# A change to a kernel

A Trainium2 kernel in raw Bass. Each change is traced through the code before it is run; then its result is given, and at the end why.

## The inputs

From the reference program:

~~~python
kernel_name = 'mk_xattn_ffn_d1_seqx_r2_6088c4'
~~~

The reference program's inputs, by name, type and shape:

~~~text
x: float32 [2, 2048, 512]
ctx_1024: float32 [2, 128, 512]
mask_Bx1xSxS2_fk0: float32 [2, 1, 2048, 128]
L0_xattn_wq_w: float32 [512, 512]
L0_xattn_wq_b: float32 [512]
L0_xattn_wk_w: float32 [512, 512]
L0_xattn_wk_b: float32 [512]
L0_xattn_wv_w: float32 [512, 512]
L0_xattn_wv_b: float32 [512]
L0_xattn_wo_w: float32 [512, 512]
L0_xattn_wo_b: float32 [512]
L0_ffn_w_freq_real: float32 [512, 512]
L0_ffn_w_freq_imag: float32 [512, 512]
L0_ffn_bias: float32 [512]
~~~

## The kernel

This version passes the check below. Parts that the changes do not touch are left out, as marked.

~~~python
from contextlib import ExitStack
import concourse.bass as bass
from concourse import mybir
ALU = mybir.AluOpType
ACT = mybir.ActivationFunctionType
AX = mybir.AxisListType
F32 = mybir.dt.float32
F32R = mybir.dt.float32r
F16 = mybir.dt.float16
D = 512
NB = 2
S = 2048
KEYS = 128
# ... lines 14 to 37 stand in the diff
        mid = {
            0: [("WO", c - 2, 0)],
            1: [("WO", c - 2, 1)],
            2: [("FF", c - 3, 0)],
# ... lines 42 to 48 stand in the diff
        lates = list(range(base + len(mid), len(fills)))
        items = []
        if 0 <= v - 2 < NS:
# ... lines 52 to 55 left out
        if 0 <= v - 3 < NS:
            items += [("PV", v - 3)]
        items += [("G", n) for n in lates]
        slots[v] = (items, held, mids)
# ... lines 60 to 75 stand in the diff
        def sem(name):
            return stack.enter_context(nc.semaphore(name))
        base = 16512
        top = nc.sbuf_usable_end
        stack.enter_context(nc.sbuf_tensor("arena", [128, (top - base) // 4 - 16], F32))
        pos = [base]
        def sb(name, shape, dt, where=None):
            n = 2 if dt == F16 else 4
            for s in shape[1:]:
                n *= s
            n = (n + 31) // 32 * 32
            a = pos[0] if where is None else where
            if where is None:
                pos[0] += n
# ... lines 90 to 154 stand in the diff
        A, PB, CX, G = bank[0:2], bank[2:4], bank[4], bank[5:8]
        d_x = [sem(f"d_x{i}") for i in range(NX)]
        d_m = [sem(f"d_m{i}") for i in range(NM)]
        d_q = [sem(f"d_q{i}") for i in range(2)]
# ... lines 159 to 182 stand in the diff
        x_d = x.rearrange("b (c t p) d -> p (b c) t d", t=2, p=128)
        m_d = mask.rearrange("b o (c t p) k -> p (b o c) t k", t=2, p=128)
        o_d = out.rearrange("b (n p) d -> p (b n) d", p=128)
        def w_view(w):
            return w.rearrange("(k p) n -> p k n", p=128)
        block = stack.enter_context(nc.Block())
        @block.sync
        def _(sp):
            def load_x(c):
# ... lines 192 to 222 stand in the diff
                    sp.dma_start_transpose(dst[:, t], src[:, t]).then_inc(d_t2[t], 16)
            def store(c, t):
                n = tile_of(c, t)
                sp.wait_ge(g_free, at["FF", c, t] + 1)
# ... lines 227 to 278 stand in the diff
            for i in range(NO):
                sp.wait_ge(d_o[i], 16 * len(range(i, 2 * NC, NO)))
        @block.tensor
        def _(pe):
            def split_mm(o, pairs):
                mm = []
                for (h, l), (m, n) in pairs:
                    mm += [(h, m), (h, n), (l, m)]
                for i, (a, b) in enumerate(mm):
                    last = pe.matmul(o, a, b, start=(i == 0), stop=(i == len(mm) - 1))
                return last
            def full_mm(o, pairs):
# ... lines 291 to 296 stand in the diff
                o = G[n % 3]
                if n >= 3:
                    pe.wait_ge(g_free, n - 2)
                if kind == "CT":
                    if c == 0:
                        pe.wait_ge(d_eye, 16)
                        pe.wait_ge(d_cx, 16)
                    for k in range(4):
# ... lines 305 to 315 stand in the diff
                elif kind == "U":
                    pe.wait_ge(p_l, 6 if c < 2 else 12)
                    pe.wait_ge(d_tb, 16)
                    u, dt = divmod(c, 2)
                    pairs = []
                    for part in range(2):
                        for k in range(2):
                            lhs = lp[:, 4 * (2 * u + part), 256 * k + 128 * dt:256 * k + 128 * dt + 128]
                            pairs.append((lhs, tb[:, 2 * part + k, :]))
                    last = full_mm(o[:], pairs)
                elif kind == "M":
                    pe.wait_ge(g_free, at["U", 3] + 1)
# ... lines 328 to 338 stand in the diff
                    pe.wait_ge(p_cl, 4 * c + 4)
                    g = slice(128 * f, 128 * f + 128)
                    last = split_mm(o[:], [((ch[:, c % 2, k, g], cl[:, c % 2, k, g]), (woh[:, k, :], wol[:, k, :]))
                                           for k in range(4)])
                elif kind == "FF":
                    pe.wait_ge(g_free, at["M", 3] + 1)
                    pe.wait_ge(d_t2[f], 32 * (c + 1))
                    last = split_mm(o[:], [((x1h[:, f, k, :], x1l[:, f, k, :]), (mh[:, k, :], ml[:, k, :]))
                                           for k in range(4)])
                last.then_inc(g_done, 1)
# ... lines 349 to 356 stand in the diff
                    pe.wait_ge(tt_done, n - 1)
                for j in range(4):
                    last = pe.matmul(A[n % 2][:, 128 * j:128 * j + 128], qs[c % 2][0:96, g, j, 128 * t:128 * t + 128],
                                     ks[0:96, g, j, c // (NC // NB), :], start=True, stop=True)
                last.then_inc(sc_done, 1)
            def turn(s, f):
# ... lines 363 to 366 left out
                for i in range(2):
                    for t in range(2):
                        a = 256 * i + 128 * t
                        last = pe.transpose(PB[f][:, a:a + 128], zs[:, s % NZ, t, 2 * f + i, :], ident[:])
                last.then_inc(pt_done, 1)
            def weigh(s):
                c, g = divmod(s, 4)
                b = c // (NC // NB)
                pe.wait_ge(pt_copied, 2 * s + 2)
# ... lines 376 to 382 stand in the diff
                                 rzb[:, s % 2, 4 * t:4 * t + 4, :], ident[:])
                for j in range(4):
                    h = 32 * (4 * g + j)
                    last = pe.matmul(CX[32 * j:32 * j + 32, 0:256], vs[:, b, h:h + 32],
                                     pt[:, s % 2, j, :], start=True, stop=True)
                last.then_inc(pv_done, 1)
            for v in range(V0, V1):
                for item in slots[v][0]:
# ... lines 391 to 394 left out
                    elif item[0] == "PT":
                        turn(*item[1:])
                    else:
# ... lines 398 to 403 stand in the diff
                kind, c, *rest = fills[n]
                f = rest[0] if rest else 0
                src = G[n % 3]
                act.wait_ge(g_done, n + 1)
                if kind == "M":
# ... lines 409 to 437 stand in the diff
                for j in range(4):
                    z = zs[:, s % NZ, t, j, :]
                    i = 4 * t + j
                    last = act.activation(z, z, ACT.Exp, bias=nbias[:, s % 4, i:i + 1], scale=-NEG,
                                          accum_out=zsum[:, s % 4, i:i + 1])
                if t == 1:
                    last.then_inc(ex_done, 1)
            def copy_pt(s, f):
# ... lines 446 to 448 left out
                act.copy(pt[:, s % 2, 2 * f:2 * f + 2, :], PB[f][:]).then_inc(pt_copied, 1)
            def copy_rec(s):
                act.wait_ge(pv_done, s + 1)
                act.copy(rec[:, s % 2, :], CX[:, 256:512]).then_inc(rc_done, 1)
            def ctx_hi(s):
                c, g = divmod(s, 4)
                act.wait_ge(cn_done, s + 1)
                if g == 0 and c >= 2:
                    act.wait_ge(g_done, at["WO", c - 2, 1] + 1)
                act.copy(ch[:, c % 2, g, :], cn[:, s % 2, :]).then_inc(ch_done, 1)
            for v in range(V0, V1):
                c, r = divmod(v, 4)
                held, mids = slots[v][1:]
                if v == -9:
                    for i in range(2):
                        k = slice(2 * i, 2 * i + 2)
                        act.wait_ge(d_wq[i], 16)
                        act.activation(wqh[:, k], wqs[:, k], ACT.Identity, scale=SQ).then_inc(w_hi, 1)
                if v == 4:
                    act.wait_ge(d_wo, 16)
                    act.activation(woh[:], wos[:], ACT.Identity, scale=SO).then_inc(w_hi, 1)
# ... lines 470 to 482 left out
                if r == 1 and 0 <= c - 2 < NC:
                    norm_hi2(c - 2, 0)
# ... lines 485 to 492 stand in the diff
                kind, c, *rest = fills[n]
                f = rest[0] if rest else 0
                src = G[n % 3]
                if n in hi_count:
                    dve.wait_ge(g_hi, hi_count[n])
                else:
                    dve.wait_ge(g_done, n + 1)
                if kind == "CT":
                    last = dve.tensor_copy(cxt[:, c], src[:].rearrange("p (k n) -> p k n", k=4))
                elif kind == "V":
# ... lines 503 to 522 stand in the diff
                    if n1 >= NO:
                        dve.wait_ge(d_o[n1 % NO], 16 * (n1 // NO))
                    last = dve.scalar_tensor_tensor(out=x1[:, n1 % NO, :], in0=src[:], scalar=1.0 / SO,
                                                    in1=xs[:, c % NX, f, :], op0=ALU.mult, op1=ALU.add)
# ... lines 527 to 533 stand in the diff
                n = 2 * s + t
                c = s // 4
                dve.wait_ge(sc_done, n + 1)
                dve.wait_ge(p_ms, c + 1)
                if t == 0 and s >= NZ:
                    dve.wait_ge(pt_done, 2 * (s - NZ) + 2)
                dve.tensor_tensor(zs[:, s % NZ, t], A[n % 2][:].rearrange("p (h k) -> p h k", h=4),
                                  ms[:, c % NM, t, :].unsqueeze(1).broadcast_to([128, 4, KEYS]),
                                  ALU.mult).then_inc(tt_done, 1)
            def zero_to_neg(s):
                z = zs[:, s % NZ].rearrange("p t h k -> p (t h k)")
                dve.wait_ge(tt_done, 2 * s + 2)
                dve.scalar_tensor_tensor(out=z, in0=z, scalar=0.0, in1=z, op0=ALU.is_equal,
                                         op1=ALU.subtract).then_inc(eq_done, 1)
# ... lines 548 to 554 left out
            def ctx_norm(s):
                dve.wait_ge(rc_done, s + 1)
# ... lines 557 to 572 stand in the diff
            def mean1(c, t):
                n = tile_of(c, t)
                dve.wait_ge(s1_done, n + 1)
                dve.bn_aggr(ag1[:, c % 2, t, :], st1[:, t, :]).then_inc(a1_done, 1)
            def stats2(c, t):
# ... lines 578 to 584 stand in the diff
                dve.wait_ge(s2_done, n + 1)
                dve.bn_aggr(ag2[:, t, :], st2[:, t, :]).then_inc(a2_done, 1)
            for v in range(V0, V1):
                c, r = divmod(v, 4)
                held, mids = slots[v][1:]
                if v == -9:
                    for i in range(2):
                        k = slice(2 * i, 2 * i + 2)
                        dve.wait_ge(w_hi, i + 1)
                        dve.scalar_tensor_tensor(out=wql[:, k], in0=wqs[:, k], scalar=SQ, in1=wqh[:, k],
                                                 op0=ALU.mult, op1=ALU.subtract).then_inc(w_lo, 1)
# ... lines 596 to 598 left out
                if 0 <= v < NS:
                    zero_to_neg(v)
                if 0 <= v - 4 < NS:
# ... lines 602 to 611 stand in the diff
                tasks += [(stats1, mean1, a, t) for a in range(NC) for t in range(2) if stats_slot(a, t) == v]
                if r == 0 and 0 <= c - 2 < NC:
                    tasks.append((stats2, mean2, c - 2, 0))
                if r == 1 and 0 <= c - 2 < NC:
# ... lines 616 to 622 left out
                if v in (6, 7):
                    k = slice(2 * (v - 6), 2 * (v - 6) + 2)
                    dve.wait_ge(w_hi, 3)
                    dve.scalar_tensor_tensor(out=wol[:, k], in0=wos[:, k], scalar=SO, in1=woh[:, k],
                                             op0=ALU.mult, op1=ALU.subtract).then_inc(w_lo, 1)
        @block.gpsimd
        def _(pool):
            small = [0]
            def step(ins):
# ... lines 632 to 677 stand in the diff
                    pool.wait_ge(ex_done, s - 3)
                pool.tensor_scalar(nbias[:, s % 4, :], nmin[:, s % 4, :], NEG, None, ALU.mult).then_inc(p_nb, 1)
            def spread(s):
# ... lines 681 to 683 left out
                pool.tensor_copy(rzb[:, s % 2], rz[:, s % 4, :].unsqueeze(2).broadcast_to([128, 8, 32])).then_inc(p_rz, 1)
            def ctx_lo(s):
                c, g = divmod(s, 4)
                pool.wait_ge(ch_done, s + 1)
                pool.tensor_tensor(cl[:, c % 2, g, :], cn[:, s % 2, :], ch[:, c % 2, g, :],
                                   ALU.subtract).then_inc(p_cl, 1)
            def fold(q):
                o1, o2 = ((ALU.add, ALU.add), (ALU.subtract, ALU.add),
                          (ALU.add, ALU.subtract), (ALU.subtract, ALU.subtract))[q]
                pool.wait_ge(d_lp[q], 16)
                for i, (a, b, o) in enumerate(((0, 1, o1), (2, 3, o1), (0, 2, o2))):
                    if i == 2:
# ... lines 696 to 733 stand in the diff
    n = D // 2
    k = np.arange(n)
    p, q = k, (D - k) % D
# ... lines 737 to 748 left out
    a[:, 0], b[:, 0], c[:, 0], d[:, 0] = wi[p, n], wi[q, n], z[0], z[0]
    a[0, 0], b[0, 0] = wr[n, n], z[0, 0]
# ... lines 751 to 756 stand in the diff
    kj = np.outer(np.arange(n), np.arange(D)) % D
    c, s = np.cos(2 * np.pi * kj / D), np.sin(2 * np.pi * kj / D)
# ... lines 759 to 762 left out
def kernel(x, ctx_1024, mask_Bx1xSxS2_fk0, L0_xattn_wq_w, L0_xattn_wq_b, L0_xattn_wk_w, L0_xattn_wk_b,
           L0_xattn_wv_w, L0_xattn_wv_b, L0_xattn_wo_w, L0_xattn_wo_b, L0_ffn_w_freq_real,
           L0_ffn_w_freq_imag, L0_ffn_bias):
    import numpy as np
    import concourse.bacc as bacc
# ... lines 768 to 781 stand in the diff
    args.append(nc.dram_tensor("out_0", (NB, S, D), F32, kind="ExternalOutput").ap())
    build(nc, *args)
    r = run_bass_kernel_spmd(nc, [arrays], core_ids=[0])
    return r.results[0]["out_0"]
~~~

## The check

Each version is built for the chip and then run in the instruction-level simulator with its race detector on. The run must end, and the outputs must be finite and agree with the reference within bounds. A version can fail by a data race, a semaphore race, a deadlock, NaN or inf, wrong values, a read of memory that it has not written, or a refusal by the build. The simulator fills memory that was never written with NaN and refuses most reads of bytes that still belong to an earlier tile.

## Change 1, to the kernel above

~~~diff
--- before.py
+++ after.py
@@ -14,24 +14,32 @@
 CH = 256
 NC = NB * S // CH
 NS = 4 * NC
-V0, V1 = -16, NS + 16
+V0, V1 = -11, NS + 16
 NEG = 1e9
 MASK_SCALE = 1e-9 / 32.0 ** 0.5 / 8.0
 EPS = 1e-5
 NX = 7
-NM = 3
+NM = 4
+NT = 2
 NZ = 3
-NO = 6
+NO = 8
 SQ = 8.0
 SO = 16.0
 def plan():
     fills, slots, held = [], {}, []
     early = {
-        -10: [("CT", 0), ("CT", 1)],
+        -10: [("CT", 0)],
         -9: [("K", 0)],
-        -8: [("K", 1)],
-        -4: [("V", 0)], -3: [("V", 1)],
-        -2: [("U", 0)], 0: [("U", 1)], 1: [("U", 2)], 2: [("U", 3)], 3: [("M", 0)], 4: [("M", 1)], 5: [("M", 2)], 7: [("M", 3)],
+        -8: [("W1", 0), ("ST", 0)],
+        -7: [("Q", 0, 0), ("Q", 0, 1)],
+        -6: [("Q", 0, 2), ("Q", 0, 3)],
+        -5: [("ST", 1), ("V", 0)],
+        -4: [("Q", 1, 0), ("Q", 1, 1)],
+        -3: [("Q", 1, 2), ("Q", 1, 3)],
+        -2: [("ST", 2)],
+        0: [("CT", 1), ("K", 1)], 1: [("V", 1)],
+        3: [("U", 0)], 4: [("U", 1)], 5: [("U", 2)], 6: [("U", 3)],
+        7: [("M", 0)], 9: [("M", 1)], 10: [("M", 2)], 11: [("M", 3)],
     }
     for v in range(V0, V1):
         c, r = divmod(v, 4)
@@ -42,7 +50,7 @@
             3: [("FF", c - 3, 1)],
         }[r]
         mid = [f for f in mid if 0 <= f[1] < NC] + early.get(v, [])
-        late = [f for f in [("Q", c + 2, r)] if 0 <= f[1] < NC]
+        late = [f for f in [("Q", c + 2, r)] if 2 <= f[1] < NC]
         base = len(fills)
         fills += mid + late
         mids = list(range(base, base + len(mid)))
@@ -60,16 +68,16 @@
         held = lates
     return fills, slots
 def stats_slot(c, t):
-    return (-15, -8, -5)[c] if c < 3 else 4 * (c - 4) + 1 + t
-def norm_slot(c):
-    return (-14, -7, -4)[c] if c < 3 else 4 * (c - 4) + 3
-def lo_slot(c, t):
-    return (-13, -6, -3)[c] if c < 3 else 4 * (c - 3) + t
+    return (-10, -7, -4)[c] if c < 3 else 4 * (c - 4) + 2 + t
+def small_slot(c):
+    return (-9, -6, -3)[c] if c < 3 else 4 * (c - 3)
+def hi_slot(c):
+    return (-9, -6, -3)[c] if c < 3 else 4 * (c - 3)
+def lo_slot(c):
+    return (-8, -5, -2)[c] if c < 3 else 4 * (c - 3) + 3
 def bo_slot(c, t):
-    return (-10, -2, -1)[c] + t if c < 3 else 4 * (c - 3) + 2 * t
-def turn_slot(c):
-    return (-12, -5, -2)[c] if c < 3 else 4 * (c - 3) + 2
-def build(nc, x, ctx_in, mask, wq, bq, wk, bk, wv, bv, wo, bo, lparts, tables, bf, eye, out):
+    return c + 1 if c < 3 else 4 * (c - 3) + 2 if t == 0 else 4 * (c - 2)
+def build(nc, x, xt, ctx_in, mask, wq, bq, wk, bk, wv, bv, wo, bo, lparts, tables, bf, eye, sel, out):
     fills, slots = plan()
     at = {f: n for n, f in enumerate(fills)}
     with ExitStack() as stack:
@@ -90,65 +98,71 @@
             assert a + n <= top, (name, a + n, top)
             return nc.alloc_sbuf_tensor_at(name, shape, dt, offset=a), a
         xs, _ = sb("xs", [128, NX, 2, D], F32)
-        xn, _ = sb("xn", [128, 2, D], F32)
-        xnh, _ = sb("xnh", [128, 2, D], F16)
-        xnl, _ = sb("xnl", [128, 2, D], F16)
-        xth, _ = sb("xth", [128, 2, 2, 4, 128], F16)
-        xtl, _ = sb("xtl", [128, 2, 2, 4, 128], F16)
+        xtr, _ = sb("xtr", [128, NT, 4, CH], F32)
+        xth, _ = sb("xth", [128, 2, 4, CH], F16)
+        xtl, _ = sb("xtl", [128, 2, 4, CH], F16)
+        srow, _ = sb("srow", [128, 2, CH], F16)
+        wz, _ = sb("wz", [128, D], F16)
+        stok, _ = sb("stok", [128, 2, 2, 128], F32)
         wqh, _ = sb("wqh", [128, 4, D], F16)
         wql, _ = sb("wql", [128, 4, D], F16)
         woh, _ = sb("woh", [128, 4, D], F16)
         wol, _ = sb("wol", [128, 4, D], F16)
-        mh, _ = sb("mh", [128, 4, D], F16)
-        ml, _ = sb("ml", [128, 4, D], F16)
         qh, _ = sb("qh", [128, 2, 4, CH], F16)
         ql, _ = sb("ql", [128, 2, 4, CH], F16)
         qs0, _ = sb("qs0", [128, 4, 4, CH], F16)
-        qs1, a_qs1 = sb("qs1", [128, 4, 4, CH], F16)
+        qs1, _ = sb("qs1", [128, 4, 4, CH], F16)
         qs = [qs0, qs1]
         ks, _ = sb("ks", [128, 4, 4, NB, KEYS], F16)
         vs, _ = sb("vs", [128, NB, D], F32)
         ident, _ = sb("ident", [128, 128], F32)
         ms, _ = sb("ms", [128, NM, 2, KEYS], F32)
-        zs, a_zs = sb("zs", [128, NZ, 2, 4, KEYS], F32)
+        zs, _ = sb("zs", [128, NZ, 2, 4, KEYS], F32)
         pt, a_pt = sb("pt", [128, 2, 4, CH], F32)
-        rec, _ = sb("rec", [128, 2, CH], F32)
+        rec, a_rec = sb("rec", [128, 2, CH], F32)
         rzb, _ = sb("rzb", [128, 2, 8, 32], F32)
-        cn, _ = sb("cn", [128, 2, CH], F32)
+        cn, a_cn = sb("cn", [128, 2, CH], F32)
         ch, a_ch = sb("ch", [128, 2, 4, CH], F16)
-        cl, _ = sb("cl", [128, 2, 4, CH], F16)
-        x1, _ = sb("x1", [128, NO, D], F32)
-        x1n, _ = sb("x1n", [128, 2, D], F32)
+        cl, a_cl = sb("cl", [128, 2, 4, CH], F16)
+        x1, a_x1 = sb("x1", [128, NO, D], F32)
         x1nh, _ = sb("x1nh", [128, 2, D], F16)
         x1nl, _ = sb("x1nl", [128, 2, D], F16)
         x1h, _ = sb("x1h", [128, 2, 4, 128], F16)
         x1l, _ = sb("x1l", [128, 2, 4, 128], F16)
-        assert pos[0] == a_ch + 32768
+        mh, _ = sb("mh", [128, 4, D], F16)
+        ml, _ = sb("ml", [128, 4, D], F16)
+        assert pos[0] == a_x1 + 32768
         tb, _ = sb("tb", [128, 4, D], F32)
         bob, _ = sb("bob", [128, D], F32)
         bfb, _ = sb("bfb", [128, D], F32)
-        bqc, _ = sb("bqc", [128, 4], F32)
+        selt, _ = sb("selt", [128, 2, 128], F32)
         bkc, _ = sb("bkc", [128, 4], F32)
-        half, _ = sb("half", [128, 2], F32)
+        half, _ = sb("half", [128, 2, 2], F32)
         st1, _ = sb("st1", [128, 2, 6], F32)
         ag1, _ = sb("ag1", [128, 2, 2, 2], F32)
-        sm1, _ = sb("sm1", [128, 2, 3, 2], F32)
+        ve1, _ = sb("ve1", [128, 2], F32)
+        rs1, _ = sb("rs1", [128, 4, 2], F32)
+        h16, _ = sb("h16", [128, 2, 2], F16)
         st2, _ = sb("st2", [128, 2, 6], F32)
         ag2, _ = sb("ag2", [128, 2, 2], F32)
-        sm2, _ = sb("sm2", [128, 2, 4], F32)
+        ve2, _ = sb("ve2", [128, 2], F32)
+        rs2, _ = sb("rs2", [128, NO], F32)
+        stu, _ = sb("stu", [128, 6], F32)
+        agu, _ = sb("agu", [128, 2], F32)
         nmin, _ = sb("nmin", [128, 4, 8], F32)
         nbias, _ = sb("nbias", [128, 4, 8], F32)
         zsum, _ = sb("zsum", [128, 4, 8], F32)
         rz, _ = sb("rz", [128, 4, 8], F32)
         us, a_us = sb("us", [128, 4, D], F32)
         wvs, a_wv = sb("wvs", [128, 4, D], F32)
-        wks, _ = sb("wks", [128, 4, D], F32, a_zs)
-        cxs, _ = sb("cxs", [128, NB, D], F32, a_zs + 8192)
-        bvb, _ = sb("bvb", [128, D], F32, a_pt + 4096)
-        cxt, _ = sb("cxt", [128, NB, 4, KEYS], F32, a_pt)
-        kh, _ = sb("kh", [128, 4, NB, KEYS], F16, a_qs1)
-        kl, _ = sb("kl", [128, 4, NB, KEYS], F16, a_qs1 + 2048)
-        lp, _ = sb("lp", [128, 16, 512], F32, a_ch)
+        wks, _ = sb("wks", [128, 4, D], F32, a_pt)
+        cxs, _ = sb("cxs", [128, NB, D], F32, a_ch)
+        cxt, _ = sb("cxt", [128, NB, 4, KEYS], F32, a_cl)
+        bvb, _ = sb("bvb", [128, D], F32, a_cn)
+        bqb, _ = sb("bqb", [128, D], F32, a_rec)
+        kh, _ = sb("kh", [128, 4, NB, KEYS], F16)
+        kl, _ = sb("kl", [128, 4, NB, KEYS], F16)
+        lp, _ = sb("lp", [128, 16, 512], F32, a_x1)
         wqs, _ = sb("wqs", [128, 4, D], F32, a_us)
         wos, _ = sb("wos", [128, 4, D], F32, a_wv)
         bank = [stack.enter_context(nc.psum_tensor(f"bank{i}", [128, 512], F32)) for i in range(8)]
@@ -159,24 +173,25 @@
         d_o = [sem(f"d_o{i}") for i in range(NO)]
         d_eye, d_cx, d_wk, d_wv, d_wo, d_bb = (sem(f"d_{n}") for n in ("eye", "cx", "wk", "wv", "wo", "bb"))
         d_wq = [sem(f"d_wq{i}") for i in range(2)]
-        d_b, d_bv, d_tb, d_ks = (sem(f"d_{n}") for n in ("b", "bv", "tb", "ks"))
+        d_b, d_bv, d_tb, d_sel = (sem(f"d_{n}") for n in ("b", "bv", "tb", "sel"))
+        d_ks = [sem(f"d_ks{i}") for i in range(NB)]
+        d_xt = [sem(f"d_xt{i}") for i in range(NT)]
         d_lp = [sem(f"d_lp{i}") for i in range(4)]
-        d_t1 = [sem(f"d_t1{i}") for i in range(2)]
         d_t2 = [sem(f"d_t2{i}") for i in range(2)]
         g_done, sc_done, pt_done, pv_done = (sem(n) for n in ("g_done", "sc_done", "pt_done", "pv_done"))
         g_hi, ex_done, pt_copied, ch_done = (sem(n) for n in ("g_hi", "ex_done", "pt_copied", "ch_done"))
         w_hi, rc_done = sem("w_hi"), sem("rc_done")
-        h1_done, h2_done = sem("h1_done"), sem("h2_done")
+        h1_done, h2_done, st_done, wz_hi = (sem(n) for n in ("h1_done", "h2_done", "st_done", "wz_hi"))
         g_free, tt_done, eq_done, mn_done = (sem(n) for n in ("g_free", "tt_done", "eq_done", "mn_done"))
         rz_done, cn_done, s1_done, a1_done, s2_done, a2_done, w_lo = (
             sem(n) for n in ("rz_done", "cn_done", "s1_done", "a1_done", "s2_done", "a2_done", "w_lo"))
-        l2_done = sem("l2_done")
-        p_l1 = sem("p_l1")
-        p_const, p_ms, p_nb, p_cl, p_n1, p_xb, p_n2, p_x1b, p_sm, p_l, p_rz = (
-            sem(n) for n in ("p_const", "p_ms", "p_nb", "p_cl", "p_n1", "p_xb", "p_n2", "p_x1b", "p_sm", "p_l", "p_rz"))
+        u_done, wz_lo = sem("u_done"), sem("wz_lo")
+        p_l1, p_l2, p_zero = (sem(n) for n in ("p_l1", "p_l2", "p_zero"))
+        p_const, p_ms, p_nb, p_cl, p_st, p_xb, p_r2, p_x1b, p_sm, p_l, p_rz = (
+            sem(n) for n in ("p_const", "p_ms", "p_nb", "p_cl", "p_st", "p_xb", "p_r2", "p_x1b", "p_sm", "p_l", "p_rz"))
         hi_count = {}
         for n, f in enumerate(fills):
-            if f[0] in ("Q", "M", "K"):
+            if f[0] in ("Q", "M", "K", "ST", "W1"):
                 hi_count[n] = len(hi_count) + 1
         def tile_of(c, t):
             return 2 * c + t
@@ -192,31 +207,25 @@
                 if c >= NX:
                     sp.wait_ge(g_free, at["WO", c - NX, 1] + 1)
                 sp.dma_start(xs[:, c % NX], x_d[:, c]).then_inc(d_x[c % NX], 16)
+            def load_xt(c):
+                if c >= NT:
+                    sp.wait_ge(p_l1, c - NT + 1)
+                sp.dma_start(xtr[:, c % NT], xt[:, c]).then_inc(d_xt[c % NT], 16)
             def load_mask(c):
                 if c >= NM:
                     sp.wait_ge(tt_done, 2 * (4 * (c - NM) + 3) + 2)
                 sp.dma_start(ms[:, c % NM], m_d[:, c]).then_inc(d_m[c % NM], 16)
             def stack_q(c):
                 sp.wait_ge(g_free, at["Q", c, 3] + 1)
-                if c == 1:
-                    sp.wait_ge(d_ks, 12 * 16)
                 if c >= 2:
                     sp.wait_ge(sc_done, 2 * (4 * (c - 2) + 3) + 2)
                 for j in range(4):
                     for k, src in enumerate((qh, ql, qh)):
                         sp.dma_start(qs[c % 2][32 * k:32 * k + 32, :, j, :],
                                      src[32 * j:32 * j + 32, c % 2, :, :]).then_inc(d_q[c % 2], 16)
-            def turn_xn(c):
-                sp.wait_ge(h1_done, c + 1)
-                sp.wait_ge(p_l1, 2 * c + 2)
-                if c >= 2:
-                    sp.wait_ge(g_done, at["Q", c - 2, 3] + 1)
-                for src, dst in ((xnh, xth), (xnl, xtl)):
-                    sp.dma_start_transpose(dst[:, c % 2].rearrange("p t k n -> p (t k) n"),
-                                           src[:].rearrange("p t d -> p (t d)")).then_inc(d_t1[c % 2], 16)
             def turn_x1n(c, t):
                 n = tile_of(c, t)
-                sp.wait_ge(l2_done, n + 1)
+                sp.wait_ge(p_l2, n + 1)
                 if c >= 1:
                     sp.wait_ge(g_done, at["FF", c - 1, t] + 1)
                 for src, dst in ((x1nh, x1h), (x1nl, x1l)):
@@ -227,52 +236,66 @@
                 sp.dma_start(o_d[:, n], x1[:, n % NO, :]).then_inc(d_o[n % NO], 16)
             def load_parts(i):
                 sp.dma_start(lp[:, 4 * i:4 * i + 4, :], lparts[:, 4 * i:4 * i + 4, :]).then_inc(d_lp[i], 16)
+            def stack_k(b):
+                sp.wait_ge(g_free, at["K", b] + 1)
+                for j in range(4):
+                    for k, src in enumerate((kh, kh, kl)):
+                        sp.dma_start(ks[32 * k:32 * k + 32, :, j, b, :],
+                                     src[32 * j:32 * j + 32, :, b, :]).then_inc(d_ks[b], 16)
+            def row(v):
+                return v.rearrange("(o n) -> o n", o=1).broadcast_to([128, D])
             sp.dma_start(cxs[:], ctx_in.rearrange("b k d -> k b d")).then_inc(d_cx, 16)
             sp.dma_start(ident[:], eye).then_inc(d_eye, 16)
             sp.dma_start(wks[:], w_view(wk)).then_inc(d_wk, 16)
-            load_x(0)
-            sp.dma_start(bqc[:], bq).then_inc(d_b, 16)
             sp.dma_start(bkc[:], bk).then_inc(d_b, 16)
             for i in range(2):
                 sp.dma_start(wqs[:, 2 * i:2 * i + 2], w_view(wq)[:, 2 * i:2 * i + 2]).then_inc(d_wq[i], 16)
+            load_x(0)
+            load_xt(0)
+            sp.dma_start(selt[:], sel).then_inc(d_sel, 16)
+            sp.dma_start(bqb[:], row(bq)).then_inc(d_sel, 16)
             load_x(1)
-            sp.dma_start(bvb[:], bv.rearrange("(o n) -> o n", o=1).broadcast_to([128, D])).then_inc(d_bv, 16)
-            sp.dma_start(bob[:], bo.rearrange("(o n) -> o n", o=1).broadcast_to([128, D])).then_inc(d_bb, 16)
-            sp.dma_start(bfb[:], bf.rearrange("(o n) -> o n", o=1).broadcast_to([128, D])).then_inc(d_bb, 16)
+            load_xt(1)
             sp.dma_start(wvs[:], w_view(wv)).then_inc(d_wv, 16)
+            sp.dma_start(bvb[:], row(bv)).then_inc(d_bv, 16)
             load_mask(0)
             load_x(2)
-            load_parts(0)
-            load_parts(1)
-            sp.dma_start(tb[:], tables).then_inc(d_tb, 16)
-            load_parts(2)
-            turn_xn(0)
-            sp.wait_ge(g_free, at["K", 1] + 1)
-            for j in range(4):
-                for k, src in enumerate((kh, kh, kl)):
-                    sp.dma_start(ks[32 * k:32 * k + 32, :, j, :, :].rearrange("p g b k -> p g (b k)"),
-                                 src[32 * j:32 * j + 32].rearrange("p g b k -> p g (b k)")).then_inc(d_ks, 16)
+            load_mask(1)
+            stack_k(0)
+            load_xt(2)
+            sp.dma_start(bob[:], row(bo)).then_inc(d_bb, 16)
+            sp.dma_start(bfb[:], row(bf)).then_inc(d_bb, 16)
             for v in range(V0, V1):
                 c, r = divmod(v, 4)
+                if v == -5:
+                    stack_q(0)
+                    sp.dma_start(tb[:], tables).then_inc(d_tb, 16)
+                    for i in range(2):
+                        load_parts(i)
+                if v == -2:
+                    stack_q(1)
+                    for i in range(2, 4):
+                        load_parts(i)
+                    for i in range(3, 5):
+                        load_x(i)
+                if v == 1:
+                    stack_k(1)
+                if v == 2:
+                    sp.wait_ge(g_done, at["V", 1] + 1)
+                    sp.dma_start(wos[:], w_view(wo)).then_inc(d_wo, 16)
                 if r == 0 and 0 <= c - 3 < NC:
                     turn_x1n(c - 3, 1)
-                if r == 0 and 1 <= c + 1 < NC:
-                    load_mask(c + 1)
+                if r == 0 and 2 <= c + 2 < NC:
+                    load_mask(c + 2)
                 if r == 0 and 0 <= c - 4 < NC:
                     store(c - 4, 1)
-                if r == 1 and 0 <= c + 1 < NC:
+                if r == 0 and 3 <= c + 4 < NC:
+                    load_xt(c + 4)
+                if r == 1 and 2 <= c + 1 < NC:
                     stack_q(c + 1)
-                for a in range(1, NC):
-                    if turn_slot(a) == v:
-                        turn_xn(a)
-                if v == 0:
-                    sp.wait_ge(g_done, at["V", 1] + 1)
-                    sp.dma_start(wos[:], w_view(wo)).then_inc(d_wo, 16)
-                if v == -3:
-                    load_parts(3)
                 if r == 3 and 0 <= c - 2 < NC:
                     turn_x1n(c - 2, 0)
-                if r == 3 and 3 <= c + 5 < NC:
+                if r == 3 and 5 <= c + 5 < NC:
                     load_x(c + 5)
                 if r == 3 and 0 <= c - 3 < NC:
                     store(c - 3, 0)
@@ -291,6 +314,11 @@
                 for i, (a, b) in enumerate(pairs):
                     last = pe.matmul(o, a, b, start=(i == 0), stop=(i == len(pairs) - 1))
                 return last
+            def stat_rows(o, c):
+                pe.wait_ge(p_st, c + 1)
+                for t in range(2):
+                    last = pe.transpose(o[:, 256 + 128 * t:384 + 128 * t], stok[:, c % 2, t], ident[:])
+                return last
             def fill(n):
                 kind, c, *rest = fills[n]
                 f = rest[0] if rest else 0
@@ -305,11 +333,17 @@
                         last = pe.transpose(o[:, 128 * k:128 * k + 128], cxs[:, c, 128 * k:128 * k + 128], ident[:])
                 elif kind == "K":
                     pe.wait_ge(d_wk, 16)
-                    pe.wait_ge(g_free, at["CT", 1] + 1)
+                    pe.wait_ge(g_free, at["CT", c] + 1)
+                    for g in range(4):
+                        last = full_mm(o[:, 128 * g:128 * g + 128],
+                                       [(wks[:, k, 128 * g:128 * g + 128], cxt[:, c, k, :]) for k in range(4)])
+                elif kind == "W1":
+                    pe.wait_ge(d_sel, 2 * 16)
                     for i in range(2):
-                        g = 2 * c + i
-                        last = full_mm(o[:, 256 * i:256 * i + 256],
-                                       [(wks[:, k, 128 * g:128 * g + 128], cxt[:, :, k, :]) for k in range(4)])
+                        pe.wait_ge(d_wq[i], 16)
+                    last = full_mm(o[:], [(selt[:, 0], wqs[:, k, :]) for k in range(4)] + [(selt[:, 1], bqb[:])])
+                elif kind == "ST":
+                    last = stat_rows(o, c)
                 elif kind == "V":
                     pe.wait_ge(d_wv, 16)
                     last = full_mm(o[:], [(cxt[:, c, k, :], wvs[:, k, :]) for k in range(4)])
@@ -328,11 +362,17 @@
                     last = full_mm(o[:], [(us[:, k, 128 * c:128 * c + 128], tb[:, k, :]) for k in range(4)])
                 elif kind == "Q":
                     pe.wait_ge(w_lo, 2)
-                    pe.wait_ge(d_t1[c % 2], 32 * (c // 2 + 1))
+                    pe.wait_ge(wz_lo, 1)
+                    pe.wait_ge(p_l1, c + 1)
+                    pe.wait_ge(st_done, c + 1)
                     g = slice(128 * f, 128 * f + 128)
-                    last = split_mm(o[:, 0:256].rearrange("p (t n) -> p t n", t=2),
-                                    [((wqh[:, k, g], wql[:, k, g]), (xth[:, c % 2, :, k, :], xtl[:, c % 2, :, k, :]))
-                                     for k in range(4)])
+                    mm = []
+                    for k in range(4):
+                        mm += [(wqh[:, k, g], xth[:, c % 2, k]), (wql[:, k, g], xth[:, c % 2, k]),
+                               (wqh[:, k, g], xtl[:, c % 2, k])]
+                    last = full_mm(o[:, 0:256], mm + [(wz[:, g], srow[:, c % 2])])
+                    if f == 2 and 3 <= c + 1 < NC:
+                        last = stat_rows(o, c + 1)
                 elif kind == "WO":
                     pe.wait_ge(w_lo, 4)
                     pe.wait_ge(ch_done, 4 * c + 4)
@@ -349,8 +389,8 @@
             def scores(s, t):
                 n = 2 * s + t
                 c, g = divmod(s, 4)
-                if s == 0:
-                    pe.wait_ge(d_ks, 12 * 16)
+                if g == 0 and c % (NC // NB) == 0:
+                    pe.wait_ge(d_ks[c // (NC // NB)], 12 * 16)
                 if g == 0:
                     pe.wait_ge(d_q[c % 2], 12 * 16 * (c // 2 + 1))
                 if n >= 2:
@@ -376,7 +416,7 @@
                 if s >= 1:
                     pe.wait_ge(cn_done, s)
                 else:
-                    pe.wait_ge(g_free, at["V", 1] + 1)
+                    pe.wait_ge(g_free, at["V", 0] + 1)
                 pe.wait_ge(p_rz, s + 1)
                 for t in range(2):
                     pe.transpose(CX[:, 256 + 128 * t:384 + 128 * t],
@@ -398,6 +438,10 @@
                         weigh(item[1])
         @block.scalar
         def _(act):
+            def stat_copy(src, c):
+                if c == 0:
+                    act.wait_ge(p_zero, 2)
+                return act.copy(srow[0:64, c % 2], src[0:64, 256:512])
             def hi(n):
                 if n not in hi_count:
                     return
@@ -409,29 +453,32 @@
                     last = act.activation(mh[:, c, :], src[:], ACT.Identity, scale=SO)
                 elif kind == "K":
                     if c == 0:
-                        act.wait_ge(d_b, 2 * 16)
-                    for i in range(2):
-                        g = 2 * c + i
-                        last = act.activation(kh[:, g], src[:, 256 * i:256 * i + 256].rearrange(
-                            "p (b k) -> p b k", b=NB), ACT.Identity, bias=bkc[:, g:g + 1])
+                        act.wait_ge(d_b, 16)
+                    for g in range(4):
+                        last = act.activation(kh[:, g, c], src[:, 128 * g:128 * g + 128], ACT.Identity,
+                                              bias=bkc[:, g:g + 1])
+                elif kind == "W1":
+                    last = act.activation(wz[:], src[:], ACT.Identity, scale=SQ)
+                elif kind == "ST":
+                    last = stat_copy(src, c)
                 elif kind == "Q":
-                    if c == 0:
-                        act.wait_ge(p_const, 2)
+                    if f == 2 and 3 <= c + 1 < NC:
+                        stat_copy(src, c + 1).then_inc(st_done, 1)
                     if f == 0 and c >= 2:
                         act.wait_ge(d_q[c % 2], 12 * 16 * (c // 2))
-                    last = act.activation(qh[:, c % 2, f, :], src[:, 0:256], ACT.Identity, bias=bqc[:, f:f + 1])
+                    last = act.copy(qh[:, c % 2, f, :], src[:, 0:256])
                 last.then_inc(g_hi, 1)
-            def norm_hi1(c):
-                act.wait_ge(p_n1, 2 * c + 2)
-                if c >= 1:
-                    act.wait_ge(d_t1[(c - 1) % 2], 32 * ((c - 1) // 2 + 1))
-                act.copy(xnh[:], xn[:]).then_inc(h1_done, 1)
+            def split_hi(c):
+                act.wait_ge(d_xt[c % NT], 16 * (c // NT + 1))
+                if c >= 2:
+                    act.wait_ge(g_done, at["Q", c - 2, 3] + 1)
+                act.copy(xth[:, c % 2], xtr[:, c % NT]).then_inc(h1_done, 1)
             def norm_hi2(c, t):
                 n = tile_of(c, t)
-                act.wait_ge(p_n2, n + 1)
+                act.wait_ge(g_free, at["WO", c, t] + 1)
                 if c >= 1:
                     act.wait_ge(d_t2[t], 32 * c)
-                act.copy(x1nh[:, t], x1n[:, t]).then_inc(h2_done, 1)
+                act.copy(x1nh[:, t], x1[:, n % NO, :]).then_inc(h2_done, 1)
             def exps(s, t):
                 if t == 0:
                     act.wait_ge(p_nb, s + 1)
@@ -485,8 +532,8 @@
                 if r == 2 and 0 <= c - 2 < NC:
                     norm_hi2(c - 2, 1)
                 for a in range(NC):
-                    if norm_slot(a) == v:
-                        norm_hi1(a)
+                    if hi_slot(a) == v:
+                        split_hi(a)
         @block.vector
         def _(dve):
             def lo(n):
@@ -503,20 +550,31 @@
                     dve.wait_ge(d_bv, 16)
                     last = dve.tensor_tensor(vs[:, c, :], src[:], bvb[:], ALU.add)
                 elif kind == "U":
-                    last = dve.tensor_scalar(us[:, c, :], src[:], 1.0 / D, None, ALU.mult)
+                    dve.bn_stats(stu[:], src[:]).then_inc(u_done, 1)
+                    dve.wait_ge(u_done, 2 * c + 1)
+                    dve.bn_aggr(agu[:], stu[:]).then_inc(u_done, 1)
+                    dve.wait_ge(u_done, 2 * c + 2)
+                    last = dve.tensor_scalar(us[:, c, :], src[:], agu[:, 0:1], 1.0 / D, ALU.subtract, ALU.mult)
                 elif kind == "M":
                     last = dve.scalar_tensor_tensor(out=ml[:, c, :], in0=src[:], scalar=SO, in1=mh[:, c, :],
                                                     op0=ALU.mult, op1=ALU.subtract)
                 elif kind == "K":
-                    for i in range(2):
-                        g = 2 * c + i
+                    for g in range(4):
                         last = dve.scalar_tensor_tensor(
-                            out=kl[:, g], in0=src[:, 256 * i:256 * i + 256].rearrange("p (b k) -> p b k", b=NB),
-                            scalar=bkc[:, g:g + 1], in1=kh[:, g], op0=ALU.add, op1=ALU.subtract)
+                            out=kl[:, g, c], in0=src[:, 128 * g:128 * g + 128], scalar=bkc[:, g:g + 1],
+                            in1=kh[:, g, c], op0=ALU.add, op1=ALU.subtract)
+                elif kind == "W1":
+                    last = dve.scalar_tensor_tensor(out=wz[32:64], in0=src[32:64], scalar=SQ, in1=wz[32:64],
+                                                    op0=ALU.mult, op1=ALU.subtract)
+                    last.then_inc(wz_lo, 1)
+                    dve.wait_ge(wz_lo, 1)
+                    dve.engine_nop().then_inc(g_free, 1)
+                    return
+                elif kind == "ST":
+                    dve.engine_nop().then_inc(g_free, 1)
+                    return
                 elif kind == "Q":
-                    last = dve.scalar_tensor_tensor(
-                        out=ql[:, c % 2, f, :], in0=src[:, 0:256], scalar=bqc[:, f:f + 1],
-                        in1=qh[:, c % 2, f, :], op0=ALU.add, op1=ALU.subtract)
+                    last = dve.tensor_tensor(ql[:, c % 2, f, :], src[:, 0:256], qh[:, c % 2, f, :], ALU.subtract)
                 elif kind == "WO":
                     n1 = tile_of(c, f)
                     dve.wait_ge(p_xb, n1 + 1)
@@ -527,7 +585,7 @@
                 elif kind == "FF":
                     n1 = tile_of(c, f)
                     dve.wait_ge(p_x1b, n1 + 1)
-                    last = dve.scalar_tensor_tensor(out=x1[:, n1 % NO, :], in0=src[:], scalar=1.0 / SO,
+                    last = dve.scalar_tensor_tensor(out=x1[:, n1 % NO, :], in0=src[:], scalar=rs2[:, n1 % NO:n1 % NO + 1],
                                                     in1=x1[:, n1 % NO, :], op0=ALU.mult, op1=ALU.add)
                 last.then_inc(g_free, 1)
             def mask_mul(s, t):
@@ -557,16 +615,12 @@
                 if s >= 2:
                     dve.wait_ge(p_cl, s - 1)
                 dve.tensor_tensor(cn[:, s % 2, :], CX[:, 0:256], rec[:, s % 2, :], ALU.mult).then_inc(cn_done, 1)
-            def norm_lo2(c, t):
-                n = tile_of(c, t)
-                dve.wait_ge(h2_done, n + 1)
-                dve.tensor_tensor(x1nl[:, t], x1n[:, t], x1nh[:, t], ALU.subtract).then_inc(l2_done, 1)
             def stats1(c, t):
                 n = tile_of(c, t)
                 if t == 0:
                     dve.wait_ge(d_x[c % NX], 16 * (c // NX + 1))
                     if c >= 2:
-                        dve.wait_ge(p_n1, 2 * (c - 2) + 2)
+                        dve.wait_ge(p_st, c - 1)
                 if n >= 2:
                     dve.wait_ge(a1_done, n - 1)
                 dve.bn_stats(st1[:, t, :], xs[:, c % NX, t, :]).then_inc(s1_done, 1)
@@ -578,7 +632,7 @@
                 n = tile_of(c, t)
                 dve.wait_ge(g_free, at["WO", c, t] + 1)
                 if n >= 2:
-                    dve.wait_ge(p_n2, n - 1)
+                    dve.wait_ge(p_r2, n - 1)
                 dve.bn_stats(st2[:, t, :], x1[:, n % NO, :]).then_inc(s2_done, 1)
             def mean2(c, t):
                 n = tile_of(c, t)
@@ -602,10 +656,6 @@
                     ctx_norm(v - 4)
                 if 0 <= v < NS:
                     least(v)
-                if r == 2 and 0 <= c - 2 < NC:
-                    norm_lo2(c - 2, 0)
-                if r == 3 and 0 <= c - 2 < NC:
-                    norm_lo2(c - 2, 1)
                 for n in held + mids:
                     lo(n)
                 tasks = []
@@ -632,46 +682,54 @@
                 small[0] += 1
                 ins.then_inc(p_sm, 1)
                 pool.wait_ge(p_sm, small[0])
-            def norm1(c):
+            def stat_cols(c):
                 pool.wait_ge(a1_done, 2 * c + 2)
-                a, m = ag1[:, c % 2], sm1[:, c % 2]
-                step(pool.tensor_scalar(m[:, 0, :], a[:, :, 1], EPS, None, ALU.add))
-                step(pool.tensor_tensor(m[:, 1, :], m[:, 0, :], half[:], ALU.pow))
-                step(pool.tensor_scalar(m[:, 2, :], a[:, :, 0], -1.0, None, ALU.mult))
-                if c >= 1:
-                    pool.wait_ge(h1_done, c)
-                    pool.wait_ge(p_l1, 2 * c)
-                for t in range(2):
-                    pool.tensor_scalar(xn[:, t, :], xs[:, c % NX, t, :], m[:, 2, t:t + 1], m[:, 1, t:t + 1],
-                                       ALU.add, ALU.mult).then_inc(p_n1, 1)
-            def norm_lo1(c, t):
+                a = ag1[:, c % 2]
+                step(pool.tensor_scalar(ve1[:], a[:, :, 1], EPS, None, ALU.add))
+                if c >= 4:
+                    pool.wait_ge(p_ms, c - 3)
+                pool.tensor_tensor(rs1[:, c % 4], ve1[:], half[:, 0], ALU.pow)
+                step(pool.tensor_tensor(a[:, :, 1], ve1[:], half[:, 1], ALU.pow))
+                step(pool.tensor_copy(h16[:], a))
+                if c >= 2:
+                    pool.wait_ge(st_done, c - 1)
+                z = stok[:, c % 2, :, 0:64].rearrange("p t (u w) -> p t u w", u=2)[:, :, :, 0:2]
+                step(pool.tensor_copy(z, h16[:].unsqueeze(2).broadcast_to([128, 2, 2, 2])))
+                pool.tensor_tensor(stok[:, c % 2, :, 2:4], a, h16[:], ALU.subtract).then_inc(p_st, 1)
+            def split_lo(c):
                 pool.wait_ge(h1_done, c + 1)
-                if c >= 1 and t == 0:
-                    pool.wait_ge(d_t1[(c - 1) % 2], 32 * ((c - 1) // 2 + 1))
-                pool.tensor_tensor(xnl[:, t], xn[:, t], xnh[:, t], ALU.subtract).then_inc(p_l1, 1)
+                pool.tensor_tensor(xtl[:, c % 2], xtr[:, c % NT], xth[:, c % 2], ALU.subtract).then_inc(p_l1, 1)
             def add_bo(c, t):
                 if c == 0 and t == 0:
                     pool.wait_ge(d_bb, 2 * 16)
-                pool.wait_ge(p_n1, 2 * c + t + 1)
+                pool.wait_ge(a1_done, 2 * c + t + 1)
                 z = xs[:, c % NX, t, :]
                 pool.tensor_tensor(z, z, bob[:], ALU.add).then_inc(p_xb, 1)
-            def norm2(c, t):
+            def rstd2(c, t):
                 n = tile_of(c, t)
                 pool.wait_ge(a2_done, n + 1)
-                m = sm2[:, t]
-                step(pool.tensor_scalar(m[:, 0:1], ag2[:, t, 1:2], EPS, None, ALU.add))
-                step(pool.tensor_tensor(m[:, 1:2], m[:, 0:1], half[:, 0:1], ALU.pow))
-                step(pool.tensor_scalar(m[:, 2:3], ag2[:, t, 0:1], -1.0, None, ALU.mult))
-                if n >= 2:
-                    pool.wait_ge(l2_done, n - 1)
+                step(pool.tensor_scalar(ve2[:, t:t + 1], ag2[:, t, 1:2], EPS, SO * SO, ALU.add, ALU.mult))
+                if n >= NO:
+                    pool.wait_ge(g_free, at["FF", (n - NO) // 2, t] + 1)
+                pool.tensor_tensor(rs2[:, n % NO:n % NO + 1], ve2[:, t:t + 1], half[:, 0, 0:1], ALU.pow).then_inc(p_r2, 1)
+            def norm_lo2(c, t):
+                n = tile_of(c, t)
+                pool.wait_ge(h2_done, n + 1)
+                pool.tensor_tensor(x1nl[:, t], x1[:, n % NO, :], x1nh[:, t], ALU.subtract).then_inc(p_l2, 1)
+            def add_bf(c, t):
+                n = tile_of(c, t)
+                pool.wait_ge(s2_done, n + 1)
+                pool.wait_ge(p_l2, n + 1)
+                pool.wait_ge(p_r2, n + 1)
                 z = x1[:, n % NO, :]
-                pool.tensor_scalar(x1n[:, t, :], z, m[:, 2:3], m[:, 1:2], ALU.add, ALU.mult).then_inc(p_n2, 1)
-                pool.wait_ge(p_n2, n + 1)
                 pool.tensor_tensor(z, z, bfb[:], ALU.add).then_inc(p_x1b, 1)
             def scale_mask(c):
                 pool.wait_ge(d_m[c % NM], 16 * (c // NM + 1))
-                z = ms[:, c % NM]
-                pool.tensor_scalar(z, z, MASK_SCALE, None, ALU.mult).then_inc(p_ms, 1)
+                pool.wait_ge(p_st, c + 1)
+                for t in range(2):
+                    z = ms[:, c % NM, t]
+                    last = pool.tensor_scalar(z, z, rs1[:, c % 4, t:t + 1], MASK_SCALE, ALU.mult, ALU.mult)
+                last.then_inc(p_ms, 1)
             def bias(s):
                 pool.wait_ge(mn_done, s + 1)
                 if s >= 4:
@@ -696,38 +754,48 @@
                         pool.wait_ge(p_l, 3 * q + 2)
                     a, b = 4 * q + a, 4 * q + b
                     pool.tensor_tensor(lp[:, a, :], lp[:, a, :], lp[:, b, :], o).then_inc(p_l, 1)
-            pool.memset(half[:], -0.5).then_inc(p_const, 1)
-            pool.wait_ge(p_const, 1)
-            pool.wait_ge(d_b, 2 * 16)
-            pool.tensor_scalar(bqc[:], bqc[:], SQ, None, ALU.mult).then_inc(p_const, 1)
+            pool.memset(half[:, 0], -0.5).then_inc(p_const, 1)
+            pool.memset(half[:, 1], 0.5).then_inc(p_const, 1)
+            pool.memset(stok[:], 0.0).then_inc(p_zero, 1)
+            pool.memset(srow[:], 0.0).then_inc(p_zero, 1)
+            pool.wait_ge(p_const, 2)
+            pool.wait_ge(p_zero, 2)
             for v in range(V0, V1):
                 c, r = divmod(v, 4)
                 if 0 <= v - 3 < NS:
                     spread(v - 3)
+                for a in range(3):
+                    if lo_slot(a) == v:
+                        split_lo(a)
+                for a in range(NC):
+                    if small_slot(a) == v:
+                        stat_cols(a)
+                if r == 1 and 0 <= c - 3 < NC:
+                    add_bf(c - 3, 0)
+                    add_bf(c - 3, 1)
                 if r == 1 and 0 <= c - 2 < NC:
-                    norm2(c - 2, 0)
+                    rstd2(c - 2, 0)
                 if r == 2 and 0 <= c - 2 < NC:
-                    norm2(c - 2, 1)
-                for a in range(NC):
-                    if norm_slot(a) == v:
-                        norm1(a)
-                for a in range(NC):
-                    if bo_slot(a, 0) == v:
-                        add_bo(a, 0)
+                    rstd2(c - 2, 1)
+                    norm_lo2(c - 2, 0)
+                if r == 3 and 0 <= c - 2 < NC:
+                    norm_lo2(c - 2, 1)
+                if v == -4:
+                    scale_mask(0)
+                if 0 <= v < NS:
+                    bias(v)
                 if 0 <= v - 4 < NS:
                     ctx_lo(v - 4)
-                if 0 <= v < NS:
-                    bias(v)
                 for a in range(NC):
                     for t in range(2):
-                        if lo_slot(a, t) == v:
-                            norm_lo1(a, t)
-                if r == 0 and 0 <= c + 1 < NC:
+                        if bo_slot(a, t) == v:
+                            add_bo(a, t)
+                if r == 0 and 1 <= c + 1 < NC:
                     scale_mask(c + 1)
-                for a in range(NC):
-                    if bo_slot(a, 1) == v:
-                        add_bo(a, 1)
-                for q in {-6: [0], -5: [1], -3: [2], -2: [3]}.get(v, []):
+                for a in range(3, NC):
+                    if lo_slot(a) == v:
+                        split_lo(a)
+                for q in {-1: [0, 1], 0: [2], 1: [3]}.get(v, []):
                     fold(q)
 def host_layout(wr, wi):
     import numpy as np
@@ -751,6 +819,12 @@
     l4 = [a, b, c, d]
     parts = np.stack([m.reshape(2, 128, n).transpose(1, 0, 2).reshape(128, 2 * n) for m in l1 + l2 + l3 + l4], 1)
     return np.ascontiguousarray(parts)
+def select_rows():
+    import numpy as np
+    z = np.zeros((128, 2, 128), np.float32)
+    z[:, 0, [0, 2, 32]] = -1.0
+    z[0, 1, [1, 3, 33]] = 1.0
+    return z
 def dft_tables():
     import numpy as np
     n = D // 2
@@ -768,14 +842,14 @@
     from concourse.bass_utils import run_bass_kernel_spmd
     nc = bacc.Bacc("TRN2", target_bir_lowering=False, num_devices=1)
     arrays = {
-        "in_x": x, "in_ctx": ctx_1024, "in_mask": mask_Bx1xSxS2_fk0,
+        "in_x": x, "in_xt": np.asarray(x).reshape(NC, CH, 4, 128).transpose(3, 0, 2, 1), "in_ctx": ctx_1024, "in_mask": mask_Bx1xSxS2_fk0,
         "in_wq": L0_xattn_wq_w, "in_bq": L0_xattn_wq_b, "in_wk": L0_xattn_wk_w, "in_bk": L0_xattn_wk_b,
         "in_wv": L0_xattn_wv_w, "in_bv": L0_xattn_wv_b, "in_wo": L0_xattn_wo_w, "in_bo": L0_xattn_wo_b,
         "in_lparts": host_layout(np.asarray(L0_ffn_w_freq_real), np.asarray(L0_ffn_w_freq_imag)),
         "in_tables": dft_tables(), "in_bf": L0_ffn_bias, "in_eye": np.eye(128, dtype=np.float32),
+        "in_sel": select_rows(),
     }
-    for n in ("in_bq", "in_bk"):
-        arrays[n] = np.asarray(arrays[n]).reshape(4, 128).T
+    arrays["in_bk"] = np.asarray(arrays["in_bk"]).reshape(4, 128).T
     arrays = {n: np.ascontiguousarray(a) for n, a in arrays.items()}
     args = [nc.dram_tensor(n, a.shape, mybir.dt.from_np(a.dtype), kind="ExternalInput").ap()
             for n, a in arrays.items()]
~~~

### Trace

1. The hunks in order.
   - Plan: V0 becomes -11, NM 4, NT 2, NO 8. New fill kinds are W1 and ST, and Q for c=0,1 moves to early slots. Late Q fills start at c=2.
   - Slots: stats, lo and bo slots are redefined, small and hi slots are new, and norm_slot and turn_slot go.
   - SBUF: xn, xnh, xnl, x1n, bqc and sm1/sm2 go. xtr, srow, wz, stok, selt, rs1, rs2, stu and others come. The aliases of wks, cxs, cxt, bvb and lp move, bqb is new and lies on rec, and kh/kl get space of their own.
   - Semaphores: d_ks becomes a list, and d_xt, st_done, wz_hi, wz_lo, u_done, p_l2, p_zero, p_st and p_r2 are new. hi_count gains ST and W1.
   - Sync: load_xt, stack_k(b) and a new load order.
   - PE: stat_rows, W1, ST, K per batch, and Q as 13 products plus statistic rows.
   - ACT: stat_copy, branches W1 and ST, split_hi.
   - DVE: U subtracts a mean; ST and W1 end in engine_nop; FF scales by rs2.
   - Pool: stat_cols, split_lo, rstd2, norm_lo2, add_bf, scale_mask with rs1.
   - Host: in_xt, in_sel, and in_bk reshaped.

2. Does the layout assert hold? From a_x1: x1 is 8*512*4=16384, x1nh, x1nl, x1h and x1l are 2048 each (8192), and mh and ml are 4096 each (8192). The sum is 32768, which meets `assert pos[0] == a_x1 + 32768`, and lp is 16*512*4=32768.

3. Does it fit? xs 28672, xtr 8192, xth+xtl 8192, srow+wz 2048, stok 2048, four weight halves 16384 give 65536. qh+ql 8192, qs 16384, ks 8192, vs 4096, ident 512, ms 4096 give 107008. zs 12288, pt 8192, rec+rzb+cn 6144, ch+cl 8192 give 141824. The x1 group gives 174592. tb 8192, bob+bfb 4096, selt 1024 give 187904. Small tiles come to 480 and the four softmax tiles to 512: 188896. us+wvs 16384 and kh+kl 4096 give 209376. With base 16512 the end is 225888. The Trainium skill's SBUF page gives 224 KiB active, 229376, with 16 KiB of it reserved; base 16512 already lies past a 16384-byte reserve. The exact value of `nc.sbuf_usable_end` is not printed, but 3488 bytes are left under that reading.

4. Do the new aliases collide? wks lies on pt: K(1) reads it in slot 0, and PT(0), whose item line is left out, feeds copy_pt through pt_done. cxs lies on ch: CT(1) reads it in slot 0, while ctx_hi(0) waits cn_done 1. bqb lies on rec, read by W1 in slot -8; copy_rec waits pv_done, later on PE. lp lies on x1, mh and ml: the U fills end in slot 6, M waits `at["U", 3] + 1`, and WO(0,0) is in slot 8. The PE page says matmuls start and complete in program order, so these hold as far as the printed lines show.

5. First trips of the fills. Order: n=0 CT0, 1 K0, 2 W1, 3 ST0, 4 Q(0,0), 5 Q(0,1), and so on. g_hi numbering: K0=1, W1=2, ST0=3, Q(0,0)=4.
   - CT0 waits d_eye and d_cx, loaded first. K0 waits d_wk and g_free 1. ACT gives kh after d_b 16 (one bkc DMA now), so g_hi=1. DVE gives kl, so g_free=2.
   - W1 waits d_sel 32 (selt and bqb) and d_wq. These loads stand ahead of stack_k(0) on SP, so SP does not block them.
   - ACT writes wz, so g_hi=2. DVE rewrites wz[32:64], so wz_lo=1, and the nop makes g_free=3.

6. ST0 on PE: n=3 waits g_free 1 and `p_st` 1. Pool reaches stat_cols(0) in slot -9 after p_const 2 and p_zero 2. It waits a1_done 2, which DVE gives in slot -10 after d_x[0]. For c=0 it waits neither p_ms nor st_done, and ends with p_st=1. The transposes of stok go to columns 256:512 of the bank, and g_done becomes 4.

7. ST0 on ACT: hi(3) waits g_done 4, then `last = stat_copy(src, c)`. stat_copy for c=0 waits p_zero 2 and is `return act.copy(srow[0:64, c % 2], src[0:64, 256:512])`, with no increment of its own. The function's tail adds only `last.then_inc(g_hi, 1)`. So g_hi=3 and st_done stays 0.

8. Q(0,0) on PE: it waits w_lo 2, wz_lo 1, p_l1 1 and `pe.wait_ge(st_done, c + 1)`, that is st_done >= 1. Who raises st_done? The one increment in the printed code is in the Q branch of hi: `if f == 2 and 3 <= c + 1 < NC: stat_copy(src, c + 1).then_inc(st_done, 1)`. Its first trip is Q(2,2), for c+1=3.
   - Could DVE's ST branch do it? It is `dve.engine_nop().then_inc(g_free, 1)`, which touches g_free only.
   - Could a left-out line? The name st_done is created by this diff, and left-out lines are untouched by it, so none can name it. The old code has no such semaphore.

9. So st_done is 0 when PE reaches Q(0,0) in slot -7. Q(2,2) is a later instruction of the same PE queue, so its bank is never filled, ACT never runs that branch, and the wait cannot be met. Even had Q(0,*) passed, st_done would reach 1 only from the copy for c=3, while Q(1,*) needs 2 and Q(2,*) needs 3.

10. What stops with it: ACT's hi(4) waits g_done 5. SP stops in stack_q(0) on g_free for Q(0,3). Pool stops by stat_cols(2), whose `pool.wait_ge(st_done, c - 1)` needs 1. DVE waits g_hi 4. Nothing outside these queues supplies the increment.

11. The remaining places, briefly. The wz and srow rows pair up: rows 0 and 2 carry -colsum times mean hi and lo, rows 1 and 3 the bias times deviation hi and lo, and rows 32 and 33 the low parts of the weights. The dropped 1/sigma returns through rs1 in scale_mask. Reuse of ag1 is closed by `dve.wait_ge(p_st, c - 1)`. Q(2,2) and its stat rows share a bank, but ACT reads both parts before g_hi and DVE waits on g_hi. No earlier race appears before slot -7.

12. Weighing: the missing increment is met on every schedule, before any score is computed or output stored. The space margin is the only earlier doubt, and it adds up under the limit. The forecast is a hang, with PE waiting at Q(0,0) for st_done >= 1.

Verdict before the run: it deadlocks (chance of passing: 3 in 100).

### Result

The version deadlocked.

~~~text
DeadlockException: Deadlock detected!
simulate(): machine quiescent with 50 timeline(s) still parked — deadlock:
  core 0 I-153: parked on SemWait { wait: SyncWait { sync_type: semaphore, id: 157, ant_name: Some("g_free"), wait_mode: sem_ge_imm, wait_value: Some(8), wait_reg: None }, receive_overhead_ns: 0 }
  core 0 I-5019: parked on SemWait { wait: SyncWait { sync_type: semaphore, id: 143, ant_name: Some("g_done"), wait_mode: sem_ge_imm, wait_value: Some(5), wait_reg: None }, receive_overhead_ns: 8 }
  core 0 I-6521: parked on SemWait { wait: SyncWait { sync_type: semaphore, id: 147, ant_name: Some("g_hi"), wait_mode: sem_ge_imm, wait_value: Some(4), wait_reg: None }, receive_overhead_ns: 7 }
[cut]
~~~

## Trying a fix

Step 9 found it: st_done is 0 at Q(0,0). The printed waits fit step 10: g_done 5 on ACT, g_hi 4 on DVE, g_free 8 on SP; the message is cut before PE. ACT's ST copy must raise st_done, and DVE can free the bank on that count.

~~~diff
--- before.py
+++ after.py
@@ -192,5 +192,5 @@
         hi_count = {}
         for n, f in enumerate(fills):
-            if f[0] in ("Q", "M", "K", "ST", "W1"):
+            if f[0] in ("Q", "M", "K", "W1"):
                 hi_count[n] = len(hi_count) + 1
         def tile_of(c, t):
@@ -444,5 +444,5 @@
                 return act.copy(srow[0:64, c % 2], src[0:64, 256:512])
             def hi(n):
-                if n not in hi_count:
+                if n not in hi_count and fills[n][0] != "ST":
                     return
                 kind, c, *rest = fills[n]
@@ -461,5 +461,6 @@
                     last = act.activation(wz[:], src[:], ACT.Identity, scale=SQ)
                 elif kind == "ST":
-                    last = stat_copy(src, c)
+                    stat_copy(src, c).then_inc(st_done, 1)
+                    return
                 elif kind == "Q":
                     if f == 2 and 3 <= c + 1 < NC:
@@ -572,4 +573,5 @@
                     return
                 elif kind == "ST":
+                    dve.wait_ge(st_done, c + 1)
                     dve.engine_nop().then_inc(g_free, 1)
                     return
~~~

ST(0), ST(1) and ST(2) now raise st_done to 1, 2 and 3, and Q(2,2) continues with 4, so the PE and Pool waits are met. ST leaves hi_count on both sides, so the g_hi numbers stay matched, and DVE frees the bank only after ACT's copy. The remaining risk is a race or wrong value that the hang hid; the traced counts and aliases speak against one. Chance of passing: 84 in 100.

The patched version passed the check.

The run confirms that the added `st_done` increments end the deadlock, and that this version has no second fault in the simulator; the patched version was not run on a chip. The patch cures the fault and gives up no part of the change. On DVE, ST now takes the `g_done` wait first, in place of the one on `g_hi`, which the wait on `st_done` already implies. The four hunks ran together, so none is proven alone. No other place needs mending in the printed lines; `wz_hi` is merely created and unused.

## Why change 1 failed

The code decides this: a `wait_ge` is met only by increments that can run before it. In one engine's queue, an increment that depends on an instruction behind the wait comes too late.

Before the change the Q fills waited on `d_t1`, which `turn_xn` raised for each chunk from 0 on, so the first chunks had no path of their own. The cycle is in the program's own semaphores, so a chip would hang too (not run); the Trainium skill's page on debugging hangs lists unsatisfiable waits as a cause.

The trace in hindsight. The forecast was right. Step 8 decided it, by searching for every increment of `st_done`; step 7 supplied the missing one.

In step 10, "Pool stops by stat_cols(2)" names only the latest possible place. Pool parks earlier, at stat_cols(1) in slot -6, which waits `a1_done` 4. DVE is held in lo(4) in slot -7 before it reaches the stats tasks for c = 1, so `a1_done` stays at 2.

The byte sum in step 3 recounts to 225888. Its doubt about the unprinted `nc.sbuf_usable_end` is settled, since the build reached simulation. Step 4 rested partly on left-out item lines. The first result leaves its aliases unexercised, while the patched version passed the check.

To carry over. When a change adds a semaphore, list each wait's required count against the increments that can run before that wait, and look first at the early or special-case paths that produce the data.
